# A change to a kernel

A Trainium2 kernel in raw Bass. Each change is traced through the code before it is run; then its result is given, and at the end why.

## The inputs

The reference program's inputs, by name, type and shape:

~~~text
x: float32 [1, 1024, 128]
ctx_1024: float32 [1, 6404, 128]
mask_BxSxS2_bk1: bool [1, 1024, 6404]
L0_xattn_Wq: float32 [128, 128]
L0_xattn_bq: float32 [128]
L0_xattn_Wk: float32 [128, 128]
L0_xattn_bk: float32 [128]
L0_xattn_Wv: float32 [128, 128]
L0_xattn_bv: float32 [128]
L0_xattn_Wo: float32 [128, 128]
L0_xattn_bo: float32 [128]
L0_ffn_gate_w: float32 [8, 128]
L0_ffn_w1: float32 [512, 8, 128]
L0_ffn_b1: float32 [8, 512]
L0_ffn_w2: float32 [128, 8, 512]
L0_ffn_b2: float32 [8, 128]
~~~

## The kernel

This version passes the check below. Parts that the changes do not touch are left out, as marked.

~~~python
import concourse.bass as bass
from concourse import mybir
from contextlib import ExitStack
F32 = mybir.dt.float32
BF16 = mybir.dt.bfloat16
U8 = mybir.dt.uint8
U16 = mybir.dt.uint16
I32 = mybir.dt.int32
ACT = mybir.ActivationFunctionType
ALU = mybir.AluOpType
AX = mybir.AxisListType
P = 128
S, D, H = 1024, 128, 16
HD = D // H
S2 = 6404
E, F = 8, 512
QT = S // P
FT = F // P
T = -(-S2 // P)
PAD = T * P - S2
KW = T * P
SCALE = float(HD) ** -0.5
BIG = 2.0 ** 100
# ... lines 24 to 29 stand in the diff
        def sb(name, shape, dt):
            return es.enter_context(nc.sbuf_tensor(name, shape, dt))
        def sem(name):
            return es.enter_context(nc.semaphore(name))
        kparts_dram = nc.dram_tensor("kparts_dram", (3, P, P), BF16, kind="Internal").ap()
        qparts_dram = nc.dram_tensor("qparts_dram", (3, P, S), BF16, kind="Internal").ap()
        mask_u8 = sb("mask_u8", [P, QT, KW], U8)
        ctx_sb = sb("ctx_sb", [P, T, D], F32)
        x_sb = sb("x_sb", [P, QT, D], F32)
        arenaA = sb("arenaA", [P, 4096], F32)
        arenaB = sb("arenaB", [P, 4, 1024], F32)
        qS = sb("qS", [P, H, S], BF16)
        arenaC = sb("arenaC", [P, 1664], F32)
        wT = sb("wT", [P, 4, D], F32)
# ... lines 44 to 46 left out
        w1T = sb("w1T", [P, E, FT, P], F32)
        w2T = sb("w2T", [P, E, FT, D], F32)
        brow = sb("brow", [1, 4, D], F32)
        ones = sb("ones", [P, 512], F32)
        ident = sb("ident", [P, P], F32)
        identb = sb("identb", [P, P], BF16)
        nbig = sb("nbig", [P, P], BF16)
        maskT = sb("maskT", [P, 2, S], BF16)
        stat = sb("stat", [P, 6, QT], F32)
        cbuf = sb("cbuf", [P, D], F32)
        cT = sb("cT", [P, P], F32)
        kres = sb("kres", [P, 2, P], F32)
        kparts = sb("kparts", [P, 3, P], BF16)
        knext = sb("knext", [P, H, P], BF16)
# ... lines 61 to 66 stand in the diff
        hot = sb("hot", [64, 64], F32)
        plan = sb("plan", [1, 72], I32)
        s2row = sb("s2row", [1, P], F32)
# ... lines 70 to 76 left out
        tmax = peak[:, 0:128].rearrange("p (h t) -> p h t", t=QT)
        rmax = peak[:, 768:896].rearrange("p (h t) -> p h t", t=QT)
        mres = peak[:, 128:384].rearrange("p (a k) -> p a k", a=2)
        mparts = peak[:, 384:576].bitcast(BF16).rearrange("p (c k) -> p c k", c=3)
        mpT = peak[:, 576:768].bitcast(BF16).rearrange("p (c k) -> p c k", c=3)
        xn = arenaA[:, 0:1024].rearrange("p (t d) -> p t d", d=D)
# ... lines 83 to 88 stand in the diff
        gate_raw = early[0:E, 1536:1664]
        b1_raw = early[0:E, 1664:2176]
# ... lines 91 to 97 stand in the diff
        x2 = after[:, 0:1024].rearrange("p (t d) -> p t d", d=D)
        xn2 = after[:, 1024:2048].rearrange("p (t d) -> p t d", d=D)
        x2T = after[:, 2048:3072]
        ctxq = after[:, 3072:4096].rearrange("p (t d) -> p t d", d=D)
        ctxqT = after[:, 4096:5120]
# ... lines 103 to 108 stand in the diff
        bank = es.enter_context(nc.psum_tensor("bank", [P, 8, 512], F32))
        maskT_ps = bank[:, 7, :].bitcast(BF16)
        b6 = bank[:, 6, :]
        names = ("x_in w_in row_in gate_in b1_in b2_in w1_in w2_in ctx_in ctxpad mask_in pad const ln "
                 "sqrt xnT_ps xT_sb q_ps q_sb qw qr qzero wt_ps wt_sb wtb_ps wtb_sb "
                 "and_ cs cs_ps cs_sb pl_ps pl_sb plan_ready act_ev pe_w acc0 "
# ... lines 115 to 122 stand in the diff
        def _(sp):
            sp.dma_start(x_sb[:, :, :], x.rearrange("a (p t) d -> p (a t) d", t=QT)).then_inc(s["x_in"], 16)
            for i, w in enumerate((Wq, Wk, Wv, Wo)):
# ... lines 126 to 134 stand in the diff
            sp.wait_ge(s["qzero"], 1)
            for c in range(NC):
                sp.dma_start(qS[c * HD:(c + 1) * HD, :, :],
                             qparts_dram[c // 3, :, :].rearrange("(h d) q -> d h q", d=HD)).then_inc(s["qr"], 16)
            def key_rows(i, chain, written, read, copied):
                sp.wait_ge(chain, i * 4 + 4)
                sp.dma_start(kparts_dram.rearrange("c p k -> p c k"), kparts[:, :, :]).then_inc(written, 16)
                sp.wait_ge(written, i * 16 + 16)
                sp.sem_inc(s["sp_at"], 1)
                sp.wait_ge(copied, i + 1)
                for c in range(NC):
                    sp.dma_start(knext[c * HD:(c + 1) * HD, :, :],
                                 kparts_dram[c % 3, :, :].rearrange("(h d) k -> d h k", d=HD)).then_inc(read, 16)
# ... lines 148 to 171 stand in the diff
            nc.gpsimd.memset(ident[:, :], 0.0).then_inc(s["const"], 1)
            pool.wait_ge(s["const"], 1)
            nc.gpsimd.affine_select(out=ident[:, :], in_=ident[:, :], compare_op=ALU.not_equal, fill=1.0,
                                    base=0, pattern=[[-1, P]], channel_multiplier=1).then_inc(s["const"], 1)
            nc.gpsimd.memset(ones[:, :], 1.0).then_inc(s["const"], 1)
            nc.gpsimd.memset(s2row[:, :], float(S2)).then_inc(s["const"], 1)
            pool.wait_ge(s["const"], 4)
            nc.gpsimd.tensor_copy(identb[:, :], ident[:, :]).then_inc(s["const"], 1)
            nc.gpsimd.memset(nbig[:, :], 0.0).then_inc(s["const"], 1)
            nc.gpsimd.memset(tri[:, :], 1.0).then_inc(s["const"], 1)
            pool.wait_ge(s["const"], 7)
            nc.gpsimd.affine_select(out=nbig[:, :], in_=nbig[:, :], compare_op=ALU.not_equal, fill=-BIG,
                                    base=0, pattern=[[-1, P]], channel_multiplier=1).then_inc(s["const"], 1)
            nc.gpsimd.affine_select(out=tri[:, :], in_=tri[:, :], compare_op=ALU.is_gt, fill=0.0,
                                    base=0, pattern=[[1, 64]], channel_multiplier=-1).then_inc(s["const"], 1)
            nc.gpsimd.iota(iota_s[:, :], [[1, 64]], base=0, channel_multiplier=0,
                           allow_small_or_imprecise_dtypes=True).then_inc(s["const"], 1)
            nc.gpsimd.iota(iota_p[:, :], [[0, 1]], base=0, channel_multiplier=1,
                           allow_small_or_imprecise_dtypes=True).then_inc(s["const"], 1)
            nc.gpsimd.iota(iota_e[:, :], [[0, QT], [1, E]], base=0, channel_multiplier=0,
                           allow_small_or_imprecise_dtypes=True).then_inc(s["const"], 1)
            nc.gpsimd.memset(mask_u8[:, :, 0:PAD], 1).then_inc(s["pad"], 1)
            nc.gpsimd.memset(ctx_sb[:, 0, :], 0.0).then_inc(s["ctxpad"], 1)
            pool.wait_ge(s["ctxpad"], 1)
            pool.dma_start(ctx_sb[PAD:P, 0, :], ctx_in[0, 0:P - PAD, :]).then_inc(s["ctx_in"], 16)
            nc.gpsimd.memset(qS[64:P, :, :].bitcast(F32), 0.0).then_inc(s["qzero"], 1)
# ... lines 198 to 213 stand in the diff
                pool.wait_ge(ct, i + 1)
# ... lines 215 to 226 stand in the diff
            c = [0]
            def step(ins):
                c[0] += 1
                ins.then_inc(done, 1)
                dve.wait_ge(done, c[0])
            mean, var, root, inv, t1 = (stat[:, k, :] for k in range(5))
            step(nc.vector.tensor_reduce(mean, xin, axis=AX.X, op=ALU.add))
# ... lines 234 to 245 left out
        def parts3(dve, dst, src, res, chain, base):
            nc.vector.tensor_copy(dst[0], src).then_inc(chain, 1)
            dve.wait_ge(chain, base + 1)
            nc.vector.tensor_tensor(res[0], src, dst[0], ALU.subtract).then_inc(chain, 1)
            dve.wait_ge(chain, base + 2)
            nc.vector.tensor_copy(dst[1], res[0]).then_inc(chain, 1)
            dve.wait_ge(chain, base + 3)
            nc.vector.tensor_tensor(dst[2], res[0], dst[1], ALU.subtract).then_inc(chain, 1)
        @block.vector
        def _(dve):
            dve.wait_ge(s["x_in"], 16)
            layer_norm(dve, x_sb[:, :, :], xn, sq, s["ln"], s["sqrt"])
            for k in range(2):
                dve.wait_ge(s["xnT_ps"], k + 1)
                nc.vector.tensor_copy(xT[:, 512 * k:512 * k + 512], bank[:, k, :]).then_inc(s["xT_sb"], 1)
# ... lines 261 to 276 stand in the diff
                dve.wait_ge(s["and_"], c)
                nc.vector.tensor_tensor(av[:, :, 0:w], av[:, :, 0:w], av[:, :, w:2 * w], ALU.bitwise_and).then_inc(s["and_"], 1)
                c += 1
            dve.wait_ge(s["and_"], c)
            ab = and_acc[:, :].bitcast(U8).rearrange("p (t b) -> p t b", b=P)[:, :, 0:4]
            nc.vector.tensor_reduce(cnt4[:, :], ab, axis=AX.X, op=ALU.add).then_inc(s["pl_sb"], 1)
            dve.wait_ge(s["pl_ps"], 1)
            nc.vector.tensor_scalar(tcol[0:T, 0:1], b6[0:T, 0:1], 4.0 * P - 0.5, None, ALU.is_lt).then_inc(s["pl_sb"], 1)
            dve.wait_ge(s["pl_ps"], 2)
            nc.vector.tensor_copy(tcol[0:T, 1:2], b6[0:T, 1:2]).then_inc(s["pl_sb"], 1)
            dve.wait_ge(s["pl_sb"], 3)
# ... lines 288 to 295 stand in the diff
            dve.wait_ge(s["cs_ps"], 2)
            nc.vector.tensor_copy(vsrow[:, :], b6[0:1, 256:384]).then_inc(s["cs_sb"], 1)
# ... lines 298 to 341 stand in the diff
                key_parts(i, s["ct"], s["ctsb"], s["kv"], s["kch"])
            def key_copy(i):
                dve.wait_ge(s["kr"], i * 144 + 144)
                nc.vector.tensor_copy(kcur[:, :, :], knext[:, :, :]).then_inc(s["kc"], 1)
# ... lines 346 to 348 left out
            def value_copy():
                nc.vector.tensor_copy(vcur[:, :, 0:HD], b6[:, 2 * P:3 * P].rearrange("p (h d) -> p h d", d=HD)).then_inc(s["vc"], 1)
            def add(i, k):
                dve.wait_ge(s["pv"], i * 8 + k + 3)
                dve.wait_ge(s["ac"], i * 8 + k + 2)
# ... lines 354 to 360 stand in the diff
            value_copy()
            mask_copy(0)
            with dve.Fori(0, n) as i:
                for k in range(8):
                    if k >= 1:
                        add(i, k - 1)
# ... lines 367 to 370 left out
                    if k == 6:
                        dve.wait_ge(s["qk"], i * 16 + 16)
                        key_copy(i + 1)
                add(i, 7)
                value_copy()
            dve.wait_ge(s["ac"], n * 8 + 2)
            nc.vector.memset(stat[:, 5, :], 0.0).then_inc(s["fin_x"], 1)
            for hf in range(2):
# ... lines 379 to 385 stand in the diff
                if hf:
                    dve.wait_ge(s["u_dve"], 5)
                nc.vector.tensor_scalar(flag, U[:, :, HD], 0.0, None, ALU.is_equal).then_inc(s["u_dve"], 1)
                dve.wait_ge(s["u_dve"], c0 + 1)
                nc.vector.scalar_tensor_tensor(weight, flag, float(S2), U[:, :, HD], ALU.mult, ALU.add).then_inc(s["u_dve"], 1)
                for t in range(4):
                    last = nc.vector.tensor_tensor(tmp[:, H * t:H * t + H, :], over(flag)[:, H * t:H * t + H, :],
                                                   vsumB[:, :].rearrange("p (h c) -> p h c", c=HD), ALU.mult)
                last.then_inc(s["u_dve"], 1)
                dve.wait_ge(s["u_dve"], c0 + 3)
                nc.vector.tensor_tensor(cq, tmp, U[:, :, 0:HD], ALU.add)
                nc.vector.reciprocal(inv, weight).then_inc(s["u_dve"], 1)
                dve.wait_ge(s["u_dve"], c0 + 4)
                nc.vector.tensor_tensor(cq, cq, over(inv), ALU.mult).then_inc(s["u_dve"], 1)
# ... lines 400 to 438 left out
            for k in range(2):
                dve.wait_ge(s["gT_ps"], k + 1)
                nc.vector.tensor_copy(epi_e[:, 512 * k:512 * k + 512], bank[0:E, k, :]).then_inc(s["gT_sb"], 1)
            dve.wait_ge(s["b2ps"], 1)
            nc.vector.tensor_tensor(x2, x2, bank[:, 2:4, :].rearrange("p a (t d) -> p (a t) d", d=D), ALU.add).then_inc(s["yacc"], 1)
            for e in range(E):
                for t in range(QT):
                    dve.wait_ge(s["yps"], e * QT + t + 1)
                    dve.wait_ge(s["yacc"], max(1, (e - 1) * QT + t + 2))
                    last = nc.vector.scalar_tensor_tensor(x2[:, t, :], bank[:, 6 + t % 2, 0:P], ge[9][:, t, e:e + 1], x2[:, t, :],
# ... lines 449 to 454 stand in the diff
            nc.scalar.activation(wT[:, :, :], bank[:, 4, :].rearrange("p (a b) -> p a b", a=4), ACT.Copy).then_inc(s["wt_sb"], 1)
# ... lines 456 to 465 stand in the diff
            with act.Fori(0, n) as i:
                for u in range(16):
                    act.wait_ge(s["qk"], i * 16 + u + 1)
# ... lines 469 to 476 stand in the diff
                for k in range(2 * FT):
                    c = e * 2 * FT + k
                    act.wait_ge(s["hps"], c + 1)
                    if e >= 2 and k == 0:
                        act.wait_ge(s["yps"], (e - 1) * QT)
                    nc.scalar.activation(hT[:, e % 2, k // 2, 512 * (k % 2):512 * (k % 2) + 512], bank[:, 4 + c % 2, :],
                                         ACT.Gelu_apprx_tanh, bias=b1T[:, k // 2, e:e + 1]).then_inc(s["hact"], 1)
        @block.tensor
        def _(pe):
            mm = nc.tensor.matmul
            pe.wait_ge(s["const"], 12)
# ... lines 488 to 498 left out
            for k in range(2):
                pe.wait_ge(s["xT_sb"], k + 1)
                mm(bank[:, 2 + k, :], wT[:, 0, :], xT[:, 512 * k:512 * k + 512], start=True, stop=False)
                last = mm(bank[:, 2 + k, :], brow[0:1, 0, :], ones[0:1, :], start=False, stop=True)
            last.then_inc(s["q_ps"], 1)
            pe.wait_ge(s["gate_in"], 16)
            pe.wait_ge(s["b1_in"], 16)
            last = nc.tensor.transpose(bank[:, 5, 0:E], gate_raw[:, :], ident[0:E, 0:E])
            for a in range(FT):
# ... lines 508 to 523 stand in the diff
            mm(b6[0:T, 1:2], tri[0:T, 0:T], tcol[0:T, 0:1], start=True, stop=True).then_inc(s["pl_ps"], 1)
# ... lines 525 to 530 stand in the diff
            mm(b6[0:1, 256:384], csT[:, :], wT[:, 2, :], start=True, stop=True).then_inc(s["cs_ps"], 1)
            pe.wait_ge(s["cs_sb"], 3)
            mm(b6[:, 384:512], ones[0:1, 0:P], vsrow[0:1, :], start=True, stop=False)
            mm(b6[:, 384:512], s2row[0:1, :], brow[0:1, 2, :], start=False, stop=True).then_inc(s["cs_ps"], 1)
            pe.wait_ge(s["cs_sb"], 4)
            pe.wait_ge(s["plan_ready"], 1)
            pe.wait_ge(s["pl_sb"], 5)
            n = pe.value_load(plan[0:1, 64:65], min_val=1, max_val=T)
            def project(i, cb, ct, ctsb, kv, values):
                pe.wait_ge(cb, i + 1)
                nc.tensor.transpose(b6[:, 0:P], cbuf[:, :], ident[:, :]).then_inc(ct, 1)
                pe.wait_ge(ctsb, i + 1)
                mm(b6[:, P:2 * P], wT[:, 1, :], cT[:, :], start=True, stop=False)
                last = mm(b6[:, P:2 * P], brow[0:1, 1, :], ones[0:1, 0:P], start=False, stop=True)
                if values:
                    mm(b6[:, 2 * P:3 * P], cT[:, :], wT[:, 2, :], start=True, stop=False)
# ... lines 547 to 578 stand in the diff
            def scores(i, u, ui, tile_of):
                pe.wait_ge(s["ex"], i * 16 + ui + 1)
                kk = u // 2
                for a in range(2):
# ... lines 583 to 585 left out
                    last = mm(o, kcur[:, h, :], qS[:, h, cols], start=False, stop=True)
                last.then_inc(s["qk"], 1)
            def mask_turn(i):
                pe.wait_ge(s["mb"], i + 1)
                for t in range(QT):
                    last = nc.tensor.transpose(maskT_ps[:, t * P:(t + 1) * P], mbf[:, t, :], identb[:, :])
# ... lines 592 to 598 stand in the diff
            scores(0, 1, 1, 0)
            with pe.Fori(0, n) as i:
                for k in range(8):
# ... lines 602 to 607 left out
                    pe.wait_ge(s["ac"], i * 8 + k + 1)
                    if k == 0:
                        pe.wait_ge(s["vc"], i + 1)
                    for j in range(4):
                        last = mm(bank[32 * j:32 * j + 32, 4 + k % 2, :], vcur[:, 4 * (k // 2) + j, :],
                                  arenaB[:, (2 * k + j // 2) % 4, 512 * (j % 2):512 * (j % 2) + 512], start=True, stop=True,
                                  tile_position=(0, 32 * j))
                    last.then_inc(s["pv"], 1)
                    if k == 1:
                        pe.wait_ge(s["kch"], i * 4 + 4)
                        project(i + 1, s["cb"], s["ct"], s["ctsb"], s["kv"], True)
                        mask_turn(i + 1)
            pe.wait_ge(s["ac"], n * 8 + 2)
            pe.wait_ge(s["vc"], n + 1)
            for hf in range(2):
                for t in range(4):
                    for gg in range(4):
                        q = (4 * hf + t) * P
                        last = nc.tensor.transpose(bank[:, 4 * hf + t, gg * P:(gg + 1) * P], accU[:, gg, q:q + P], ident[:, :])
                last.then_inc(s["u_ps"], 1)
            for t in range(QT):
                pe.wait_ge(s["u_dve"], 5 * (t // 4) + 5)
# ... lines 630 to 641 stand in the diff
                if t % 4 == 3:
                    last.then_inc(s["x2T_ps"], 1)
            pe.wait_ge(s["x2T_sb"], 2)
            for t in range(QT):
                last = mm(bank[:, 2, t * E:(t + 1) * E], x2T[:, t * P:(t + 1) * P], gateT[:, :], start=True, stop=True)
            last.then_inc(s["lg"], 1)
            def up(e):
                for k in range(2 * FT):
                    c = e * 2 * FT + k
                    if c >= 2:
                        pe.wait_ge(s["hact"], c - 1)
                    mm(bank[:, 4 + c % 2, :], w1T[:, e, k // 2, :], x2T[:, 512 * (k % 2):512 * (k % 2) + 512],
                       start=True, stop=True).then_inc(s["hps"], 1)
# ... lines 655 to 696 left out
~~~

## The check

Each version is built for the chip and then run in the instruction-level simulator with its race detector on. The run must end, and the outputs must be finite and agree with the reference within bounds. A version can fail by a data race, a semaphore race, a deadlock, NaN or inf, wrong values, a read of memory that it has not written, or a refusal by the build. The simulator fills memory that was never written with NaN and refuses most reads of bytes that still belong to an earlier tile.

## Change 1, to the kernel above

~~~diff
--- before.py
+++ after.py
@@ -24,6 +24,9 @@
 EPS = 1e-5
 GATE_STEPS = 18
 NC = 9
+CHUNKS = -(-T // 4)
+BOUND = 40.0
+CTX_CUTS = [(1, 12), (12, 24), (24, 36), (36, T)]
 SHIFT_ROW = 96
 def build(nc, x, ctx_in, mask, Wq, bq, Wk, bk, Wv, bv, Wo, bo, gate_w, w1, b1, w2, b2, out):
     with ExitStack() as es:
@@ -61,6 +64,9 @@
         vcur = sb("vcur", [P, H, 32], F32)
         cnt4 = sb("cnt4", [P, T], F32)
         tcol = sb("tcol", [64, 4], F32)
+        headsel = sb("headsel", [P, H], F32)
+        norms = sb("norms", [H, 24], F32)
+        bound = sb("bound", [1, 4], F32)
         tri = sb("tri", [64, 64], F32)
         iota_s = sb("iota_s", [64, 64], F32)
         iota_p = sb("iota_p", [64, 1], F32)
@@ -83,6 +89,7 @@
         sq = arenaA[:, 1024:2048].rearrange("p (t d) -> p t d", d=D)
         qres = [arenaA[:, 1024:2048]]
         qparts = arenaA[:, 2048:3584].bitcast(BF16).rearrange("p (c q) -> p c q", c=3)
+        ctx_cT = w2T[:, :, :, :].rearrange("p e a d -> p (e a d)")[:, 0:1024].rearrange("p (b k) -> p b k", b=2)
         early = w2T[:, :, :, :].rearrange("p e a d -> p (e a d)")
         xT = early[:, 0:1024]
         wraw = early[:, 1024:1536].rearrange("p (a d) -> p a d", a=4)
@@ -91,7 +98,7 @@
         and_acc = arenaC[:, 0:KW // 4].bitcast(I32)
         kcur = arenaC[:, 0:1024].bitcast(BF16).rearrange("p (h k) -> p h k", h=H)
         mbf = arenaC[:, 1024:1536].bitcast(BF16).rearrange("p (t k) -> p t k", t=QT)
-        w2raw = arenaA[:, :].rearrange("p (e f) -> p e f", e=E)
+        w2raw = qS[:, 0:8, :].rearrange("p h q -> p (h q)").bitcast(F32).rearrange("p (e f) -> p e f", e=E)
         accU = arenaA[:, :].rearrange("p (g q) -> p g q", g=4)
         w1raw = arenaB[:, :, :].rearrange("p a (e d) -> p a e d", e=E)
         after = ctx_sb[:, :, :].rearrange("p t d -> p (t d)")
@@ -103,6 +110,7 @@
         sq2 = after[:, 5120:6144].rearrange("p (t d) -> p t d", d=D)
         g = after[:, 5120:5888].rearrange("p (a b) -> p a b", a=12)
         epi_e = after[0:E, 3072:4096]
+        squares = early[:, 2176:3200].rearrange("p (b k) -> p b k", b=2)
         hT = mask_u8[:, :, :].rearrange("p t k -> p (t k)").bitcast(F32)[:, 0:8192].rearrange(
             "p (b t q) -> p b t q", b=2, t=FT)
         maskw = mask_u8[:, :, :].bitcast(I32)
@@ -115,8 +123,9 @@
                  "m_cb m_ct m_ctsb m_kv m_kch m_kw m_kr m_kc m_mb m_qk m_red m_max m_fin m_finT m_finsb shift "
                  "cb ct ctsb kv kch kw kr kc vc mb mt mc qk ex pv ac "
                  "u_ps u_dve cq_ps cq_sb at_ps x2s ln2 sqrt2 x2T_ps x2T_sb lg gt gtexp gT_ps gT_sb "
-                 "hps hact yps yacc b2ps moe outs kinit vinit fin_x sp_at pool_at").split()
+                 "hps hact yps yacc b2ps moe outs kinit vinit fin_x sp_at pool_at dve_at pe_at hs qn_ps qn kn_ps kn bd bd_ps bd_sqrt bd_row kones sqr cc_ps cc_sb kk_ps").split()
         s = {n: sem(n) for n in names}
+        ctx_in_s = [sem(f"ctx_in{k}") for k in range(len(CTX_CUTS))]
         mask_in = [sem(f"mask_in{t}") for t in range(QT)]
         block = es.enter_context(nc.Block())
         @block.sync
@@ -126,9 +135,9 @@
                 sp.dma_start(wraw[:, i, :], w).then_inc(s["w_in"], 16)
             for i, b in enumerate((bq, bk, bv, bo)):
                 sp.dma_start(brow[0:1, i, :], b.rearrange("(a n) -> a n", a=1)).then_inc(s["row_in"], 16)
-            m = mask.rearrange("a (p t) k -> p (a t) k", t=QT)
-            for t in range(QT):
-                sp.dma_start(mask_u8[:, t, PAD:KW], m[:, t, :]).then_inc(mask_in[t], 16)
+            c = ctx_in[0, P - PAD:S2, :].rearrange("(t p) d -> p t d", p=P)
+            for k, (t0, t1) in enumerate(CTX_CUTS):
+                sp.dma_start(ctx_sb[:, t0:t1, :], c[:, t0 - 1:t1 - 1, :]).then_inc(ctx_in_s[k], 16)
             sp.wait_ge(s["q_sb"], 4)
             sp.dma_start(qparts_dram.rearrange("c p q -> p c q"), qparts[:, :, :]).then_inc(s["qw"], 16)
             sp.wait_ge(s["qw"], 16)
@@ -148,24 +157,30 @@
             sp.wait_ge(s["plan_ready"], 1)
             n = sp.value_load(plan[0:1, 64:65], min_val=1, max_val=T)
             sp.wait_ge(s["kinit"], 1)
-            with sp.Fori(0, n + 1) as i:
-                key_rows(i, s["m_kch"], s["m_kw"], s["m_kr"], s["m_kc"])
-            sp.wait_ge(s["m_kr"], n * 144 + 144)
-            sp.sem_inc(s["sp_at"], 1)
-            for c in range(3):
-                sp.wait_ge(s["m_finsb"], 1)
-                sp.dma_start(qS[SHIFT_ROW + c:SHIFT_ROW + c + 1, :, :].rearrange("a h (t q) -> a (h t) q", q=P),
-                             mpT[:, c, :]).then_inc(s["shift"], 16)
+            general = sp.value_load(plan[0:1, 65:66], min_val=0, max_val=1)
+            with sp.If(general):
+                with sp.Fori(0, n + 1) as i:
+                    key_rows(i, s["m_kch"], s["m_kw"], s["m_kr"], s["m_kc"])
+                sp.wait_ge(s["m_kr"], n * 144 + 144)
+                sp.sem_inc(s["sp_at"], 1)
+                for c in range(3):
+                    sp.wait_ge(s["m_finsb"], 1)
+                    sp.dma_start(qS[SHIFT_ROW + 1 + c:SHIFT_ROW + 2 + c, :, :].rearrange("a h (t q) -> a (h t) q", q=P),
+                                 mpT[:, c, :]).then_inc(s["shift"], 16)
             with sp.Fori(0, n + 1) as i:
                 key_rows(i, s["kch"], s["kw"], s["kr"], s["kc"])
+            sp.wait_ge(s["ac"], n * 8 + 2)
+            sp.sem_inc(s["sp_at"], 1)
+            sp.wait_ge(s["vc"], n + 1)
+            sp.sem_inc(s["sp_at"], 1)
+            sp.wait_ge(s["qk"], n * 16 + 2)
+            sp.dma_start(w1raw, w1.rearrange("(a p) e d -> p a e d", p=P)).then_inc(s["w1_in"], 16)
+            sp.dma_start(w2raw, w2).then_inc(s["w2_in"], 16)
             sp.wait_ge(s["yacc"], E * QT + 1)
             sp.dma_start(out.rearrange("a (p t) d -> p (a t) d", t=QT), x2).then_inc(s["outs"], 16)
             sp.wait_ge(s["outs"], 16)
         @block.gpsimd
         def _(pool):
-            pool.dma_start(ctx_sb[:, 1:T, :], ctx_in[0, S2 - (T - 1) * P:S2, :].rearrange("(t p) d -> p t d", p=P)
-                           ).then_inc(s["ctx_in"], 16)
-            pool.dma_start(w1raw, w1.rearrange("(a p) e d -> p a e d", p=P)).then_inc(s["w1_in"], 16)
             pool.dma_start(gate_raw[:, :], gate_w).then_inc(s["gate_in"], 16)
             pool.dma_start(b1_raw[:, :], b1).then_inc(s["b1_in"], 16)
             pool.dma_start(b2_sb[:, :], b2).then_inc(s["b2_in"], 16)
@@ -198,16 +213,14 @@
             pool.wait_ge(s["qzero"], 1)
             nc.gpsimd.memset(knext[64:P, :, :].bitcast(F32), 0.0).then_inc(s["qzero"], 1)
             pool.wait_ge(s["qzero"], 2)
-            nc.gpsimd.memset(knext[SHIFT_ROW:SHIFT_ROW + 3, :, :], 1.0).then_inc(s["kinit"], 1)
-            pool.wait_ge(s["kinit"], 1)
+            nc.gpsimd.memset(knext[SHIFT_ROW:SHIFT_ROW + 4, :, :], 1.0).then_inc(s["kones"], 1)
+            pool.wait_ge(s["kones"], 1)
+            nc.gpsimd.memset(qS[SHIFT_ROW:SHIFT_ROW + 1, :, :], 1.0).then_inc(s["qzero"], 1)
+            pool.wait_ge(s["qzero"], 3)
             nc.gpsimd.memset(vcur[:, :, :], 0.0).then_inc(s["qzero"], 1)
-            pool.wait_ge(s["qzero"], 3)
+            pool.wait_ge(s["qzero"], 4)
             nc.gpsimd.memset(vcur[:, :, HD:HD + 1], 1.0).then_inc(s["vinit"], 1)
-            pool.wait_ge(s["wtb_sb"], 8)
-            pool.wait_ge(s["qw"], 16)
-            pool.dma_start(w2raw, w2.rearrange("d e f -> d e f")).then_inc(s["w2_in"], 16)
             pool.wait_ge(s["plan_ready"], 1)
-            pool.wait_ge(s["ctx_in"], 32)
             n = pool.value_load(plan[0:1, 64:65], min_val=1, max_val=T)
             def tile_in(i, cb, ct, mb, mask_used, per_tile):
                 tile = pool.value_load(plan[0:1, bass.ds(i, 1)], min_val=0, max_val=T - 1)
@@ -215,12 +228,14 @@
                 nc.gpsimd.tensor_copy(cbuf[:, :], ctx_sb[:, bass.ds(tile, 1), :].rearrange("p a d -> p (a d)")).then_inc(cb, 1)
                 pool.wait_ge(mask_used, i * per_tile + 1)
                 nc.gpsimd.tensor_copy(mbf[:, :, :], mask_u8[:, :, bass.ds(tile * P, P)]).then_inc(mb, 1)
-            with pool.Fori(0, n + 1) as i:
-                tile_in(i, s["m_cb"], s["m_ct"], s["m_mb"], s["m_qk"], 16)
-            pool.wait_ge(s["m_ct"], n + 2)
-            pool.sem_inc(s["pool_at"], 1)
-            pool.wait_ge(s["m_mb"], n + 1)
-            pool.sem_inc(s["pool_at"], 1)
+            general = pool.value_load(plan[0:1, 65:66], min_val=0, max_val=1)
+            with pool.If(general):
+                with pool.Fori(0, n + 1) as i:
+                    tile_in(i, s["m_cb"], s["m_ct"], s["m_mb"], s["m_qk"], 16)
+                pool.wait_ge(s["m_ct"], n + 2)
+                pool.sem_inc(s["pool_at"], 1)
+                pool.wait_ge(s["m_mb"], n + 1)
+                pool.sem_inc(s["pool_at"], 1)
             with pool.Fori(0, n + 1) as i:
                 tile_in(i, s["cb"], s["ct"], s["mb"], s["mt"], 1)
         def layer_norm(dve, xin, xout, scratch, done, sqrt_done):
@@ -261,16 +276,30 @@
             dve.wait_ge(s["q_ps"], 1)
             qp = bank[:, 2:4, :].rearrange("p a b -> p (a b)")
             parts3(dve, [qparts[:, k, :] for k in range(3)], qp, [qres[0]], s["q_sb"], 0)
+            dve.wait_ge(s["const"], 12)
+            nc.vector.tensor_reduce(headsel[:, :], ident[:, :].rearrange("p (h d) -> p h d", d=HD), axis=AX.X, op=ALU.add).then_inc(s["hs"], 1)
+            dve.wait_ge(s["qn_ps"], 1)
+            nc.vector.tensor_reduce(norms[:, 16:18], bank[0:H, 6:8, :], axis=AX.X, op=ALU.max).then_inc(s["qn"], 1)
+            def key_norms(c):
+                dve.wait_ge(s["kn_ps"], c + 1)
+                nc.vector.tensor_reduce(norms[:, c:c + 1], bank[0:H, 2 + c % 2, 0:min(512, KW - 512 * c)], axis=AX.X, op=ALU.max).then_inc(s["kn"], 1)
             dve.wait_ge(s["pad"], 1)
             dve.wait_ge(mask_in[0], 16)
             for t in range(1, QT):
                 dve.wait_ge(mask_in[t], 16)
                 if t > 1:
                     dve.wait_ge(s["and_"], t - 1)
+                for k in range(2 * t - 2, 2 * t if t < QT - 1 else CHUNKS):
+                    key_norms(k)
                 nc.vector.tensor_tensor(and_acc[:, :], maskw[:, 0, :] if t == 1 else and_acc[:, :], maskw[:, t, :],
                                         ALU.bitwise_and).then_inc(s["and_"], 1)
             c = QT - 1
             w = P // 4
+            dve.wait_ge(s["kn"], CHUNKS)
+            nc.vector.tensor_reduce(norms[:, 18:19], norms[:, 0:CHUNKS], axis=AX.X, op=ALU.max).then_inc(s["bd"], 1)
+            nc.vector.tensor_reduce(norms[:, 19:20], norms[:, 16:18], axis=AX.X, op=ALU.max).then_inc(s["bd"], 1)
+            dve.wait_ge(s["bd"], 2)
+            nc.vector.tensor_tensor(norms[:, 20:21], norms[:, 18:19], norms[:, 19:20], ALU.mult).then_inc(s["bd"], 1)
             av = and_acc[:, :].rearrange("p (t w) -> p t w", w=w)
             while w > 1:
                 w //= 2
@@ -288,8 +317,14 @@
             nc.vector.tensor_scalar(hot[0:T, :], iota_s[0:T, :], tcol[0:T, 1:2], tcol[0:T, 0:1], ALU.is_equal, ALU.mult).then_inc(s["pl_sb"], 1)
             dve.wait_ge(s["pl_ps"], 3)
             nc.vector.tensor_copy(plan[0:1, 0:64], b6[0:1, 64:128]).then_inc(s["pl_sb"], 1)
-            nc.vector.tensor_scalar(plan[0:1, 64:65], b6[0:1, 128:129], 1.0, None, ALU.max).then_inc(s["plan_ready"], 1)
-            dve.wait_ge(s["ctx_in"], 32)
+            nc.vector.tensor_scalar(plan[0:1, 64:65], b6[0:1, 128:129], 1.0, None, ALU.max).then_inc(s["pl_sb"], 1)
+            dve.wait_ge(s["bd_ps"], 1)
+            nc.vector.tensor_reduce(bound[:, 0:1], bank[0:1, 4, 0:H], axis=AX.X, op=ALU.max).then_inc(s["bd"], 1)
+            dve.wait_ge(s["bd_sqrt"], 1)
+            nc.vector.tensor_scalar(bound[:, 2:3], bound[:, 1:2], BOUND / SCALE, None, ALU.is_le).then_inc(s["bd"], 1)
+            dve.wait_ge(s["bd"], 5)
+            nc.vector.tensor_scalar(plan[0:1, 65:66], bound[:, 2:3], -1.0, 1.0, ALU.mult, ALU.add).then_inc(s["bd"], 1)
+            nc.vector.scalar_tensor_tensor(bound[:, 3:4], bound[:, 1:2], -1.0, bound[:, 2:3], ALU.mult, ALU.mult).then_inc(s["plan_ready"], 1)
             nc.vector.tensor_reduce(csum[:, :], ctx_sb[:, :, :].rearrange("p t d -> p d t"), axis=AX.X, op=ALU.add).then_inc(s["cs_sb"], 1)
             dve.wait_ge(s["cs_ps"], 1)
             nc.vector.tensor_copy(csT[:, :], b6[:, 200:201]).then_inc(s["cs_sb"], 1)
@@ -298,44 +333,51 @@
             dve.wait_ge(s["cs_ps"], 3)
             nc.vector.tensor_copy(vsumB[:, :], b6[:, 384:512]).then_inc(s["cs_sb"], 1)
             dve.wait_ge(s["plan_ready"], 1)
+            dve.wait_ge(s["bd_row"], 1)
+            dve.wait_ge(s["kones"], 1)
+            nc.vector.tensor_copy(knext[SHIFT_ROW:SHIFT_ROW + 1, :, :].rearrange("p h k -> p (h k)"), bank[SHIFT_ROW:SHIFT_ROW + 1, 7, 0:1].broadcast_to([1, H * P])).then_inc(s["kinit"], 1)
             n = dve.value_load(plan[0:1, 64:65], min_val=1, max_val=T)
-            nc.vector.memset(rmax[:, :, :], -4.0 * BIG).then_inc(s["m_max"], 1)
             def key_parts(i, ct, ctsb, kv, kch):
                 dve.wait_ge(ct, i + 2)
                 nc.vector.tensor_copy(cT[:, :], b6[:, 0:P]).then_inc(ctsb, 1)
                 dve.wait_ge(kv, i + 1)
                 parts3(dve, [kparts[:, k, :] for k in range(3)], b6[:, P:2 * P], [kres[:, 0, :]], kch, i * 4)
-            dve.sem_inc(s["m_kc"], 1)
-            dve.sem_inc(s["m_red"], 2)
-            def key_parts_max(i):
-                key_parts(i, s["m_ct"], s["m_ctsb"], s["m_kv"], s["m_kch"])
-            key_parts_max(0)
-            with dve.Fori(0, n) as i:
-                dve.wait_ge(s["m_kr"], i * 144 + 144)
-                dve.wait_ge(s["m_qk"], i * 16 + 1)
-                nc.vector.tensor_copy(kcur[:, :, :], knext[:, :, :]).then_inc(s["m_kc"], 1)
-                for u in range(16):
-                    t, hh = u // 2, u % 2
-                    dve.wait_ge(s["m_qk"], i * 16 + u + 2)
-                    if u == 0:
-                        dve.wait_ge(s["m_max"], i + 1)
-                    nc.vector.tensor_reduce(tmax[:, 8 * hh:8 * hh + 8, t], bank[:, 2 * hh:2 * hh + 2, :].rearrange("p a (h k) -> p (a h) k", k=P),
-                                            axis=AX.X, op=ALU.max).then_inc(s["m_red"], 1)
-                    if u == 3:
-                        dve.wait_ge(s["m_kw"], i * 16 + 16)
-                        key_parts_max(i + 1)
-                dve.wait_ge(s["m_red"], i * 16 + 18)
-                nc.vector.tensor_tensor(rmax[:, :, :], rmax[:, :, :], tmax[:, :, :], ALU.max).then_inc(s["m_max"], 1)
-            dve.wait_ge(s["m_max"], n + 1)
-            m2 = rmax[:, :, :].rearrange("p h t -> p (h t)")
-            nc.vector.tensor_scalar(mres[:, 0, :], m2, -BIG / 4, -1.0, ALU.max, ALU.mult).then_inc(s["m_fin"], 1)
-            dve.wait_ge(s["m_fin"], 1)
-            parts3(dve, [mparts[:, k, :] for k in range(3)], mres[:, 0, :], [mres[:, 1, :]], s["m_fin"], 1)
-            dve.wait_ge(s["m_finT"], 1)
-            nc.vector.tensor_copy(mpT[:, :, :], bank[:, 0, 0:192].bitcast(BF16).rearrange("p (c q) -> p c q", c=3)).then_inc(s["m_finsb"], 1)
-            dve.wait_ge(s["m_kr"], n * 144 + 144)
-            dve.wait_ge(s["shift"], 48)
-            dve.wait_ge(s["wtb_ps"], 16)
+            general = dve.value_load(plan[0:1, 65:66], min_val=0, max_val=1)
+            with dve.If(general):
+                nc.vector.memset(rmax[:, :, :], -4.0 * BIG).then_inc(s["m_max"], 1)
+                dve.sem_inc(s["m_kc"], 1)
+                dve.sem_inc(s["m_red"], 2)
+                def key_parts_max(i):
+                    key_parts(i, s["m_ct"], s["m_ctsb"], s["m_kv"], s["m_kch"])
+                key_parts_max(0)
+                with dve.Fori(0, n) as i:
+                    dve.wait_ge(s["m_kr"], i * 144 + 144)
+                    dve.wait_ge(s["m_qk"], i * 16 + 1)
+                    nc.vector.tensor_copy(kcur[:, :, :], knext[:, :, :]).then_inc(s["m_kc"], 1)
+                    for u in range(16):
+                        t, hh = u // 2, u % 2
+                        dve.wait_ge(s["m_qk"], i * 16 + u + 2)
+                        if u == 0:
+                            dve.wait_ge(s["m_max"], i + 1)
+                        nc.vector.tensor_reduce(tmax[:, 8 * hh:8 * hh + 8, t], bank[:, 2 * hh:2 * hh + 2, :].rearrange("p a (h k) -> p (a h) k", k=P),
+                                                axis=AX.X, op=ALU.max).then_inc(s["m_red"], 1)
+                        if u == 3:
+                            dve.wait_ge(s["m_kw"], i * 16 + 16)
+                            key_parts_max(i + 1)
+                    dve.wait_ge(s["m_red"], i * 16 + 18)
+                    nc.vector.tensor_tensor(rmax[:, :, :], rmax[:, :, :], tmax[:, :, :], ALU.max).then_inc(s["m_max"], 1)
+                dve.wait_ge(s["m_max"], n + 1)
+                m2 = rmax[:, :, :].rearrange("p h t -> p (h t)")
+                nc.vector.tensor_scalar(mres[:, 0, :], m2, -BIG / 4, -1.0, ALU.max, ALU.mult).then_inc(s["m_fin"], 1)
+                dve.wait_ge(s["m_fin"], 1)
+                parts3(dve, [mparts[:, k, :] for k in range(3)], mres[:, 0, :], [mres[:, 1, :]], s["m_fin"], 1)
+                dve.wait_ge(s["m_finT"], 1)
+                nc.vector.tensor_copy(mpT[:, :, :], bank[:, 0, 0:192].bitcast(BF16).rearrange("p (c q) -> p c q", c=3)).then_inc(s["m_finsb"], 1)
+                dve.wait_ge(s["m_kr"], n * 144 + 144)
+                dve.wait_ge(s["shift"], 48)
+                dve.wait_ge(s["m_kw"], n * 16 + 16)
+                dve.sem_inc(s["dve_at"], 1)
+            dve.wait_ge(s["qw"], 16)
             nc.vector.memset(arenaA[:, :], 0.0).then_inc(s["ac"], 1)
             dve.sem_inc(s["kc"], 1)
             def parts(i):
@@ -354,7 +396,6 @@
                 a = accU[:, k // 2, 512 * (k % 2):512 * (k % 2) + 512]
                 nc.vector.tensor_tensor(a, bank[:, 4 + k % 2, :], a, ALU.add).then_inc(s["ac"], 1)
             dve.sem_inc(s["ac"], 1)
-            dve.wait_ge(s["m_kw"], n * 16 + 16)
             parts(0)
             key_copy(0)
             dve.wait_ge(s["vinit"], 1)
@@ -379,7 +420,7 @@
                 dve.wait_ge(s["u_ps"], hf + 1)
                 U = bank[:, 4 * hf:4 * hf + 4, :].rearrange("p t (k c) -> p (t k) c", c=32)
                 c0 = 5 * hf
-                flag, weight, inv, tmp = (arenaB[:, 2 + (k == 3), 64 * (k % 3):64 * (k % 3) + (512 if k == 3 else 64)] for k in range(4))
+                flag, weight, inv, tmp = (after[:, 5120 + 64 * k:5120 + 64 * k + (512 if k == 3 else 64)] for k in range(4))
                 cq = ctxq[:, 4 * hf:4 * hf + 4, :].rearrange("p t (h c) -> p (t h) c", c=HD)
                 tmp = tmp.rearrange("p (k c) -> p k c", c=HD)
                 over = lambda a: a.rearrange("p (k a) -> p k a", a=1).broadcast_to([P, 64, HD])
@@ -449,6 +490,9 @@
                                                           ALU.mult, ALU.add).then_inc(s["yacc"], 1)
         @block.scalar
         def _(act):
+            m = mask.rearrange("a (p t) k -> p (a t) k", t=QT)
+            for t in range(QT):
+                act.dma_start(mask_u8[:, t, PAD:KW], m[:, t, :]).then_inc(mask_in[t], 16)
             act.wait_ge(s["ln"], 6)
             nc.scalar.activation(stat[:, 2, :], stat[:, 1, :], ACT.Sqrt).then_inc(s["sqrt"], 1)
             act.wait_ge(s["wt_ps"], 1)
@@ -456,10 +500,24 @@
             act.wait_ge(s["wt_ps"], 2)
             nc.scalar.activation(gateT[:, :], bank[:, 5, 0:E], ACT.Copy).then_inc(s["wt_sb"], 1)
             nc.scalar.activation(b1T[:, :, :], bank[:, 5, 64:64 + FT * E].rearrange("p (a e) -> p a e", a=FT), ACT.Copy).then_inc(s["wt_sb"], 1)
-            for k in range(16):
-                act.wait_ge(s["wtb_ps"], k + 1)
-                dst = w1T[:, k % 8, :, :] if k < 8 else w2T[:, k - 8, :, :]
-                nc.scalar.activation(dst, bank[:, 4 + k % 2, :].rearrange("p (a b) -> p a b", a=FT), ACT.Copy).then_inc(s["wtb_sb"], 1)
+            act.wait_ge(s["q_sb"], 2)
+            for k in range(2):
+                nc.scalar.activation(squares[:, k, :], bank[:, 2 + k, :], ACT.Square).then_inc(s["sqr"], 1)
+            for c in range(CHUNKS + 1):
+                if c < CHUNKS:
+                    w = min(512, KW - 512 * c)
+                    act.wait_ge(s["cc_ps"], c + 1)
+                    nc.scalar.activation(ctx_cT[:, c % 2, 0:w], bank[:, c % 2, 0:w], ACT.Copy).then_inc(s["cc_sb"], 1)
+                if c >= 1:
+                    w = min(512, KW - 512 * (c - 1))
+                    act.wait_ge(s["kk_ps"], c)
+                    if c < 3:
+                        act.wait_ge(s["qn_ps"], 1)
+                    else:
+                        act.wait_ge(s["kn_ps"], c - 2)
+                    nc.scalar.activation(squares[:, (c - 1) % 2, 0:w], bank[:, 6 + (c - 1) % 2, 0:w], ACT.Square).then_inc(s["sqr"], 1)
+            act.wait_ge(s["bd"], 4)
+            nc.scalar.activation(bound[:, 1:2], bound[:, 0:1], ACT.Sqrt, scale=1.01).then_inc(s["bd_sqrt"], 1)
             act.wait_ge(s["plan_ready"], 1)
             n = act.value_load(plan[0:1, 64:65], min_val=1, max_val=T)
             act.sem_inc(s["ex"], 2)
@@ -469,8 +527,13 @@
                     act.wait_ge(s["pv"], i * 8 + u // 2 + 1)
                     nc.scalar.activation(arenaB[:, u % 4, :], bank[:, 2 * (u % 2):2 * (u % 2) + 2, :].rearrange("p a b -> p (a b)"),
                                          ACT.Exp, scale=SCALE).then_inc(s["ex"], 1)
-            act.wait_ge(s["ln2"], 6)
-            nc.scalar.activation(stat[:, 2, :], stat[:, 1, :], ACT.Sqrt).then_inc(s["sqrt2"], 1)
+            for k in range(16):
+                act.wait_ge(s["wtb_ps"], k + 1)
+                dst = w1T[:, k % 8, :, :] if k < 8 else w2T[:, k - 8, :, :]
+                nc.scalar.activation(dst, bank[:, 6 + k % 2, :].rearrange("p (a b) -> p a b", a=FT), ACT.Copy).then_inc(s["wtb_sb"], 1)
+                if k == 7:
+                    act.wait_ge(s["ln2"], 6)
+                    nc.scalar.activation(stat[:, 2, :], stat[:, 1, :], ACT.Sqrt).then_inc(s["sqrt2"], 1)
             act.wait_ge(s["gt"], 2)
             nc.scalar.activation(g[:, 1, :], g[:, 0, :], ACT.Exp).then_inc(s["gtexp"], 1)
             for e in range(E):
@@ -508,16 +571,39 @@
                 last = nc.tensor.transpose(bank[:, 5, 64 + a * E:64 + (a + 1) * E], b1_raw[:, a * P:(a + 1) * P], ident[0:E, 0:E])
             last.then_inc(s["wt_ps"], 1)
             pe.wait_ge(s["wt_sb"], 3)
-            pe.wait_ge(s["w1_in"], 16)
-            for k in range(16):
-                if k >= 2:
-                    pe.wait_ge(s["wtb_sb"], k - 1)
-                if k == 8:
-                    pe.wait_ge(s["w2_in"], 16)
-                for a in range(FT):
-                    src = w1raw[:, a, k, :] if k < 8 else w2raw[:, k - 8, a * P:(a + 1) * P]
-                    last = nc.tensor.transpose(bank[:, 4 + k % 2, a * P:(a + 1) * P], src, ident[:, :])
-                last.then_inc(s["wtb_ps"], 1)
+            pe.wait_ge(s["hs"], 1)
+            for k in range(2):
+                pe.wait_ge(s["sqr"], k + 1)
+                last = mm(bank[0:H, 6 + k, :], headsel[:, :], squares[:, k, :], start=True, stop=True)
+            last.then_inc(s["qn_ps"], 1)
+            pe.wait_ge(s["qn"], 1)
+            pe.wait_ge(s["q_sb"], 4)
+            pe.wait_ge(s["ctx_in"], 16)
+            cuts = {t0: k for k, (t0, _) in enumerate(CTX_CUTS)}
+            for c in range(CHUNKS + 2):
+                if c < CHUNKS:
+                    tiles = range(4 * c, min(4 * c + 4, T))
+                    if c >= 2:
+                        pe.wait_ge(s["cc_sb"], c - 1)
+                    for t in tiles:
+                        if t in cuts:
+                            pe.wait_ge(ctx_in_s[cuts[t]], 16)
+                        last = nc.tensor.transpose(bank[:, c % 2, (t - 4 * c) * P:(t - 4 * c + 1) * P], ctx_sb[:, t, :], ident[:, :])
+                    last.then_inc(s["cc_ps"], 1)
+                if 1 <= c <= CHUNKS:
+                    w = min(512, KW - 512 * (c - 1))
+                    pe.wait_ge(s["cc_sb"], c)
+                    if c >= 3:
+                        pe.wait_ge(s["sqr"], c)
+                    mm(bank[:, 6 + (c - 1) % 2, 0:w], wT[:, 1, :], ctx_cT[:, (c - 1) % 2, 0:w], start=True, stop=False)
+                    mm(bank[:, 6 + (c - 1) % 2, 0:w], brow[0:1, 1, :], ones[0:1, 0:w], start=False, stop=True).then_inc(s["kk_ps"], 1)
+                if c >= 2:
+                    w = min(512, KW - 512 * (c - 2))
+                    pe.wait_ge(s["sqr"], c + 1)
+                    if c >= 4:
+                        pe.wait_ge(s["kn"], c - 3)
+                    mm(bank[0:H, 2 + (c - 2) % 2, 0:w], headsel[:, :], squares[:, (c - 2) % 2, 0:w], start=True, stop=True).then_inc(s["kn_ps"], 1)
+            pe.wait_ge(s["sqr"], CHUNKS + 2)
             pe.wait_ge(s["pl_sb"], 1)
             mm(b6[0:T, 0:1], cnt4[:, :], ones[:, 0:1], start=True, stop=True).then_inc(s["pl_ps"], 1)
             pe.wait_ge(s["pl_sb"], 2)
@@ -525,6 +611,10 @@
             pe.wait_ge(s["pl_sb"], 4)
             mm(b6[0:1, 64:128], iota_p[0:T, :], hot[0:T, :], start=True, stop=True)
             mm(b6[0:1, 128:129], tcol[0:T, 0:1], ones[0:T, 0:1], start=True, stop=True).then_inc(s["pl_ps"], 1)
+            pe.wait_ge(s["bd"], 3)
+            mm(bank[0:1, 4, 0:H], norms[:, 20:21], ident[0:H, 0:H], start=True, stop=True).then_inc(s["bd_ps"], 1)
+            pe.wait_ge(s["plan_ready"], 1)
+            mm(bank[:, 7, 0:1], ones[0:1, 0:P], bound[0:1, 3:4], start=True, stop=True).then_inc(s["bd_row"], 1)
             pe.wait_ge(s["cs_sb"], 1)
             mm(b6[:, 200:201], csum[:, :], ones[:, 0:1], start=True, stop=True).then_inc(s["cs_ps"], 1)
             pe.wait_ge(s["cs_sb"], 2)
@@ -547,32 +637,36 @@
                     last = mm(b6[:, 2 * P:3 * P], ones[0:1, 0:P], brow[0:1, 2, :], start=False, stop=True)
                 last.then_inc(kv, 1)
             pe.wait_ge(s["qr"], 16 * NC)
-            pe.wait_ge(s["qzero"], 1)
-            pe.sem_inc(s["m_ct"], 1)
-            pe.sem_inc(s["m_qk"], 1)
-            project(0, s["m_cb"], s["m_ct"], s["m_ctsb"], s["m_kv"], False)
-            with pe.Fori(0, n) as i:
-                pe.wait_ge(s["m_kc"], i + 2)
-                pe.wait_ge(s["m_mb"], i + 1)
-                for u in range(16):
-                    t, hh = u // 2, u % 2
-                    pe.wait_ge(s["m_red"], i * 16 + u + 1)
-                    for a in range(2):
-                        o = bank[:, 2 * hh + a, :]
-                        mm(o, nbig[:, :], mbf[:, t, :].rearrange("p (a k) -> p a k", a=1).broadcast_to([P, 4, P]), start=True, stop=False)
-                        for b in range(4):
-                            h = 8 * hh + 4 * a + b
-                            last = mm(o[:, b * P:(b + 1) * P], qS[:, h, t * P:(t + 1) * P], kcur[:, h, :], start=False, stop=(b == 3))
-                    last.then_inc(s["m_qk"], 1)
-                    if u == 3:
-                        pe.wait_ge(s["m_kch"], i * 4 + 4)
-                        project(i + 1, s["m_cb"], s["m_ct"], s["m_ctsb"], s["m_kv"], False)
-            pe.wait_ge(s["m_fin"], 5)
-            pt = bank[:, 0, 0:192].bitcast(BF16)
-            for c in range(3):
-                last = nc.tensor.transpose(pt[:, c * P:(c + 1) * P], mparts[:, c, :], identb[:, :])
-            last.then_inc(s["m_finT"], 1)
-            pe.wait_ge(s["m_kch"], n * 4 + 4)
+            pe.wait_ge(s["qzero"], 4)
+            general = pe.value_load(plan[0:1, 65:66], min_val=0, max_val=1)
+            with pe.If(general):
+                pe.sem_inc(s["m_ct"], 1)
+                pe.sem_inc(s["m_qk"], 1)
+                project(0, s["m_cb"], s["m_ct"], s["m_ctsb"], s["m_kv"], False)
+                with pe.Fori(0, n) as i:
+                    pe.wait_ge(s["m_kc"], i + 2)
+                    pe.wait_ge(s["m_mb"], i + 1)
+                    for u in range(16):
+                        t, hh = u // 2, u % 2
+                        pe.wait_ge(s["m_red"], i * 16 + u + 1)
+                        for a in range(2):
+                            o = bank[:, 2 * hh + a, :]
+                            mm(o, nbig[:, :], mbf[:, t, :].rearrange("p (a k) -> p a k", a=1).broadcast_to([P, 4, P]), start=True, stop=False)
+                            for b in range(4):
+                                h = 8 * hh + 4 * a + b
+                                last = mm(o[:, b * P:(b + 1) * P], qS[:, h, t * P:(t + 1) * P], kcur[:, h, :], start=False, stop=(b == 3))
+                        last.then_inc(s["m_qk"], 1)
+                        if u == 3:
+                            pe.wait_ge(s["m_kch"], i * 4 + 4)
+                            project(i + 1, s["m_cb"], s["m_ct"], s["m_ctsb"], s["m_kv"], False)
+                pe.wait_ge(s["m_fin"], 5)
+                pt = bank[:, 0, 0:192].bitcast(BF16)
+                for c in range(3):
+                    last = nc.tensor.transpose(pt[:, c * P:(c + 1) * P], mparts[:, c, :], identb[:, :])
+                last.then_inc(s["m_finT"], 1)
+                pe.wait_ge(s["m_kch"], n * 4 + 4)
+                pe.wait_ge(s["shift"], 48)
+                pe.sem_inc(s["pe_at"], 1)
             pe.sem_inc(s["ct"], 1)
             pe.sem_inc(s["pv"], 2)
             pe.sem_inc(s["mt"], 1)
@@ -592,7 +686,6 @@
                 last.then_inc(s["mt"], 1)
             project(0, s["cb"], s["ct"], s["ctsb"], s["kv"], True)
             mask_turn(0)
-            pe.wait_ge(s["shift"], 48)
             pe.wait_ge(s["kc"], 2)
             pe.wait_ge(s["mc"], 1)
             scores(0, 0, 0, 0)
@@ -630,12 +723,26 @@
                 last = nc.tensor.transpose(bank[:, t // 4, (t % 4) * P:(t % 4 + 1) * P], ctxq[:, t, :], ident[:, :])
                 if t % 4 == 3:
                     last.then_inc(s["cq_ps"], 1)
+            def expert_weights():
+                pe.wait_ge(s["w1_in"], 16)
+                for k in range(16):
+                    if k >= 2:
+                        pe.wait_ge(s["wtb_sb"], k - 1)
+                    if k == 0:
+                        pe.wait_ge(s["u_dve"], 10)
+                    if k == 8:
+                        pe.wait_ge(s["w2_in"], 16)
+                    for a in range(FT):
+                        src = w1raw[:, a, k, :] if k < 8 else w2raw[:, k - 8, a * P:(a + 1) * P]
+                        last = nc.tensor.transpose(bank[:, 6 + k % 2, a * P:(a + 1) * P], src, ident[:, :])
+                    last.then_inc(s["wtb_ps"], 1)
             for t in range(QT):
                 pe.wait_ge(s["cq_sb"], t // 4 + 1)
                 o = bank[:, 2 + t // 4, (t % 4) * P:(t % 4 + 1) * P]
                 mm(o, ctxqT[:, t * P:(t + 1) * P], wT[:, 3, :], start=True, stop=False)
                 last = mm(o, ones[0:1, 0:P], brow[0:1, 3, :], start=False, stop=True)
             last.then_inc(s["at_ps"], 1)
+            expert_weights()
             pe.wait_ge(s["ln2"], 12)
             for t in range(QT):
                 last = nc.tensor.transpose(bank[:, t // 4, (t % 4) * P:(t % 4 + 1) * P], xn2[:, t, :], ident[:, :])
~~~

### Trace

1. Hunks in order.
 - Constants: `CHUNKS` = ceil(51/4) = 13, `BOUND`, `CTX_CUTS`.
 - Tensors: `headsel`, `norms`, `bound`. Views: `ctx_cT` (w2T floats 0:1024), `squares` (w2T 2176:3200), `w2raw` moved to qS.
 - Names: `dve_at` to `kk_ps`, and four `ctx_in_s`.
 - SP: context loads in pieces, mask loads moved to ACT, max pass under `If(general)`, expert loads moved to the end.
 - Pool: ones rows 96..99 of knext, row 96 of qS, max pass under `If`.
 - DVE: head norms, bound, plan[65], knext row 96, max pass under `If`, scratch moved from arenaB to `after`.
 - ACT: squares, context copies, bound root, expert copies after the loop.
 - PE: norm pipeline on banks 0..3, 6, 7; bound on banks 4 and 7; `expert_weights` late on banks 6 and 7.

2. Shapes. T = 51, PAD = 124, KW = 6528. `ctx_in[0, 4:6404]` is 6400 rows, 50 tiles; the cuts cover tiles 1..50. The Pool DMA fills the last 4 rows of tile 0, so `ctx_in` reaches 16, which is what PE now waits for. The last chunk, 12, has tiles 48..50 and w = 384. `norms` uses columns 0..12 and 16..20 of 24.

3. Does the space still fit? The new tensors take 64 + 96 + 16 bytes per partition. The Trainium skill gives about 208 KiB usable. Some allocations are left out, so no total can be formed; the growth is under 200 bytes.

4. q norms. ACT waits `q_sb >= 2`; DVE's two PSUM reads of banks 2 and 3 are exactly `q_sb` 1 and 2, and its last two operations read SBUF. No bank collision there. `squares` lies beyond b1_raw (ending at 2176). PE waits `hs`, `sqr` 1 and 2, writes banks 6 and 7, and then waits `qn` before reusing them.

5. Chunk pipeline, c = 0, 1, 2.
 - Banks 0/1: `xT_sb` 2 was waited earlier, so the old contents have been read. c = 2 rewrites bank 0 after `cc_sb >= 1`.
 - `ctx_cT` shares xT's bytes: ACT writes it only after `cc_ps` 1, behind the q matmuls in PE's completion order.
 - Chunk 0's keys go to bank 6 at c = 1, chunk 1's to bank 7 at c = 2; bank 6 again at c = 3 needs `sqr >= 3`, and `sqr` 3 is chunk 0's square.
 - `squares` slot 0: ACT at c = 1 waits `qn_ps`, at c = 3 waits `kn_ps >= 1`, which is chunk 0's read.
 - Banks 2/3: c = 2 needs the q reads, closed by `q_sb >= 4` and `sqr >= 2`; c = 4 waits `kn >= 1`.

6. Can the pipeline lock? Middle trip c = 7: ACT waits `cc_ps >= 8`, issued in PE trip 7 after PE trip 6, which needed `sqr >= 7`, from ACT trip 5. PE trip 7 then needs `cc_sb >= 7` and `sqr >= 8`, both from ACT trip 6. ACT trip 7 needs `kk_ps >= 7` (PE trip 7) and `kn_ps >= 5` (PE trip 6). Every wait points backwards. Last: PE c = 14 needs `sqr >= 15`; ACT's c = 13 makes 2 + 13 = 15. DVE's `key_norms` calls are 0,1 / 2,3 / ... / 10,11 / 12, thirteen in order; their mask waits depend only on ACT DMAs issued at its start.

7. Bound chain. `bd` counts 1, 2 (reductions), 3 (product), 4 (bank 4 reduce), 5 (`is_le`), 6 (plan[65]). PE waits 3, ACT waits 4, DVE waits 5: matched. Does the reduction of norms 16:18 lack a wait on `qn`? PE waited `qn` before the work leading to `kn_ps`, and DVE waited that, so the chain orders it. plan[65] is signalled by `bd` 6, but readers wait only `plan_ready`; that is attached to the next DVE instruction, and the Trainium skill calls the VectorE queue strict FIFO while warning that adjacent read-after-write is unsafe. DVE itself waits `plan_ready`. The remaining question is whether the later increment covers the earlier write. `last.then_inc(s["u_dve"], 1)` covers four writes that way, and `plan[0:1, 0:64]`, read by Pool after `plan_ready` alone, needs the same; the checked code already depends on it, though that is not a stated rule.

8. Bank 7 column: PE writes it after `plan_ready`, DVE copies partition 96 after `bd_row`. Next PE write of bank 7 is `mask_turn(0)`, behind `project(0)`, whose `ctsb` wait comes from DVE after that copy. Partition 96 to partition 96, fp32 to bf16 in SBUF: legal.

9. knext row 96: the Pool zeroing and ones are ordered by `qzero` 2 and `kones`; DVE waits `kones`; SP waits `kinit`. `key_rows` writes partitions 0..71 only. qS row 96 is covered by PE's `qzero >= 4`. In the bounded case rows 97..99 of qS are zero, so the shift is -bound; in the general case the bound row is zero and the DMA fills 97..99.

10. Are the values safe? Bound times SCALE is at most 40, so exponents stay above about -80, exp about 1.8e-35: nonzero in fp32, with a finite reciprocal. The 1.01 inside the root absorbs rounding; a rounded common shift cancels on normalisation.

11. Skipped branch. With `general` = 0 no engine waits on an m_ semaphore outside its `If`: the `shift`, `m_kw` and `m_kr` waits moved inside. `qw` replaces the arenaA guard that `wtb_ps` gave, since qparts lies there; SP had it read out. `ct`, `mt`, `kc` seeds remain outside.

12. Late loads. arenaB: `ac >= n*8+2` means all pv matmuls are done, hence all exps. qS: `qk >= n*16+2` equals two initial scores plus 16 per trip. Both DMAs follow those waits. DVE scratch in `after` spans 5120..5824 of 6528; ctx_sb's last Pool read feeds the project before the final `vc`. Whether lines 400 to 438 touch arenaB is left out.

13. `expert_weights` overwrites banks 6/7 after `u_dve >= 10`, five per half. ACT at k = 7 waits `ln2 >= 6`; DVE gets there from `at_ps`, issued earlier by PE, so no cycle. PE's k = 9 needs `wtb_sb` 8, incremented before that wait. The last two w2T copies precede `hact` on ACT, ahead of any down product that uses hT.

14. Weighing: no certain fault was found. The riskiest new access is the reading of plan[65] behind `plan_ready` alone; `.then_inc(s["plan_ready"], 1)` on the following DVE instruction closes it, provided completion is in order. Hidden scratch in arenaB is the other doubt. The forecast is a pass.

Verdict before the run: it passes the check (chance of passing: 81 in 100).

### Result

The version passed the check.

## Why change 1 passed

A near version failed with a data race:

~~~text
PsumBankConflict: PSUM bank conflict (core 0): DVE READ(bank) and the earlier PE WRITE(bank) both use PSUM bank 6, partitions 0-31, and nothing orders them: the earlier instruction is PE instruction #1235 and engine DVE is only synchronized with PE instructions through #1234.
Prior Instruction I-2208 :  PE Matmult out=[dt.float32@bank_set+3580:[[4096, 1], [1, 1]]] in=[dt.float32@ones_set:[[512, 1], [1, 1]], dt.float32@ones_set:[[512, 1], [1, 1]]] start_tensor_calc=True stop_tensor_calc=True tile_size=(32, 32) tile_position=(0, 0)  update:S[qk_end]++1
[cut]
~~~

From that version to this one:

~~~diff
--- before.py
+++ after.py
@@ -124,5 +124,5 @@
                  "cb ct ctsb kv kch kw kr kc vc mb mt mc qk ex pv ac "
                  "u_ps u_dve cq_ps cq_sb at_ps x2s ln2 sqrt2 x2T_ps x2T_sb lg gt gtexp gT_ps gT_sb "
-                 "hps hact yps yacc b2ps moe outs kinit vinit fin_x sp_at pool_at dve_at pe_at hs qn_ps qn kn_ps kn bd bd_ps bd_sqrt bd_row kones sqr cc_ps cc_sb kk_ps qk_end").split()
+                 "hps hact yps yacc b2ps moe outs kinit vinit fin_x sp_at pool_at dve_at pe_at hs qn_ps qn kn_ps kn bd bd_ps bd_sqrt bd_row kones sqr cc_ps cc_sb kk_ps").split()
         s = {n: sem(n) for n in names}
         ctx_in_s = [sem(f"ctx_in{k}") for k in range(len(CTX_CUTS))]
@@ -174,5 +174,5 @@
             sp.wait_ge(s["vc"], n + 1)
             sp.sem_inc(s["sp_at"], 1)
-            sp.wait_ge(s["qk_end"], 1)
+            sp.wait_ge(s["qk"], n * 16 + 2)
             sp.dma_start(w1raw, w1.rearrange("(a p) e d -> p a e d", p=P)).then_inc(s["w1_in"], 16)
             sp.dma_start(w2raw, w2).then_inc(s["w2_in"], 16)
@@ -711,5 +711,4 @@
                         project(i + 1, s["cb"], s["ct"], s["ctsb"], s["kv"], True)
                         mask_turn(i + 1)
-            nc.tensor.matmul(b6[0:1, 508:509], ones[0:1, 0:1], ones[0:1, 0:1], start=True, stop=True).then_inc(s["qk_end"], 1)
             pe.wait_ge(s["ac"], n * 8 + 2)
             pe.wait_ge(s["vc"], n + 1)
~~~

The likeliest place to break was the tail of the main loop, where `sp.wait_ge(s["qk"], n * 16 + 2)` has to hold the expert-weight loads until PE has finished reading qS. The near version signalled that point with an extra matmul into `b6[0:1, 508:509]`. The message's offset 3580 is 6 × 512 + 508, so the write lands in bank 6.

DVE's last `value_copy()` reads `b6[:, 2 * P:3 * P]`, columns 256 to 383, and is likely the blamed read. It follows `add(i, 7)`, which waits for the last pv matmul. That fits DVE being synchronized only through #1234, one short of #1235. The columns are disjoint, but the rule in the message is the bank and partitions. The Trainium skill states the same rule by bank × quadrant and gives a hardware error on trn2. No run shows the near version on a chip.

Waiting on `qk` reuses the increment already on the score matmuls, so PE writes nothing new there. The next printed PE writes to bank 6 are the accU transposes, behind `pe.wait_ge(s["vc"], n + 1)`. `vc` counts one copy before the loop and one at the end of each of its n trips, so that wait covers the final read.

The trace in hindsight. The forecast was right. Step 12 decided it: it gates the late loads with `qk` and `ac`. Its count for `qk`, two initial scores plus 16 per trip, rests partly on left-out lines, because the calls inside PE's loop are not printed. ACT's `act.wait_ge(s["qk"], i * 16 + u + 1)` agrees with 16 per trip.

Step 14 ranked plan[65] as the riskiest access, while the near run points at the bank 6 tail. Step 13 gives the bank 6 and 7 reuse after `u_dve` 10, but no step tests the final `value_copy()` against later PE writes. The pass settles, for the simulator only, the doubts about plan[65] behind `plan_ready` and hidden scratch in arenaB.

To carry over. When a load is moved behind a pipelined loop, gate it on a semaphore that the real last readers already increment. An added matmul used as a signal is itself a PSUM write, and must be ordered against every other engine's read of that bank and quadrant, even at other columns.
